# A change to a kernel

A Trainium2 kernel in raw Bass. Each change is traced through the code before it is run; then its result is given, and at the end why.

## The inputs

From the reference program:

~~~python
kernel_name = 'mk_adaln_d1_jaxref_r8_40161d'
_drawn_inputs = setup_inputs
def setup_inputs(seed: int=0):
    np.random.seed(seed)
    _w = jnp.asarray
    def _L0_attn_setup():
        import jax, jax.numpy as jnp
        import numpy as np
        B, L, E, H = (4, 128, 128, 16)
        D = E // H
        SPARSITY = 0.4
        NEG_INF = jnp.float32(-1e+30)
        key = jax.random.key(seed)
        ks = jax.random.split(key, 8)
        s = 0.02
        return {'hidden_states': jax.random.normal(ks[0], (B, L, E), jnp.float32), 'qkv_w': jax.random.normal(ks[1], (3 * E, E), jnp.float32) * s, 'qkv_b': jax.random.normal(ks[2], (3 * E,), jnp.float32) * s, 'r_w1': jax.random.normal(ks[3], (E // 4, E), jnp.float32) * s, 'r_b1': jax.random.normal(ks[4], (E // 4,), jnp.float32) * s, 'r_w2': jax.random.normal(ks[5], (H, E // 4), jnp.float32) * s, 'r_b2': jax.random.normal(ks[6], (H,), jnp.float32) * s}
    _L0_attn_in = _L0_attn_setup()
    def _L0_ffn_setup():
        import jax, jax.numpy as jnp
        import numpy as np
        B, T, D, E = (4, 128, 128, 8)
        HD = 4 * D
        key = jax.random.key(seed)
        k1, k2, k3, k4 = jax.random.split(key, 4)
        std = 0.5 * D ** (-0.5)
        bound = 3.0 ** 0.5 * std
        x = jax.random.normal(k1, (B, T, D), dtype=jnp.float32)
        router_w = jax.random.normal(k2, (E, D), dtype=jnp.float32) * 0.02
        expert_fc = jax.random.uniform(k3, (E, D, HD), dtype=jnp.float32, minval=-bound, maxval=bound)
        expert_proj = jax.random.normal(k4, (E, D, HD), dtype=jnp.float32) * 0.02
        return {'x': x, 'router_w': router_w, 'expert_fc': expert_fc, 'expert_proj': expert_proj}
    _L0_ffn_in = _L0_ffn_setup()
    _L0_c = _w((lambda *s: np.random.randn(*s).astype(np.float32) * 0.05)(1, 128))
    _L0_wmod = _w((lambda *s: np.random.randn(*s).astype(np.float32) * 0.05)(128, 6 * 128) * 128 ** (-0.5))
    _d = {'L0_attn_hidden_states': _L0_attn_in['hidden_states'], 'L0_attn_qkv_w': _L0_attn_in['qkv_w'], 'L0_attn_qkv_b': _L0_attn_in['qkv_b'], 'L0_attn_r_w1': _L0_attn_in['r_w1'], 'L0_attn_r_b1': _L0_attn_in['r_b1'], 'L0_attn_r_w2': _L0_attn_in['r_w2'], 'L0_attn_r_b2': _L0_attn_in['r_b2'], 'L0_ffn_router_w': _L0_ffn_in['router_w'], 'L0_ffn_expert_fc': _L0_ffn_in['expert_fc'], 'L0_ffn_expert_proj': _L0_ffn_in['expert_proj'], 'L0_c': _L0_c, 'L0_wmod': _L0_wmod}
    _x0 = _d['L0_attn_hidden_states']
    _d['L0_attn_hidden_states'] = jax.random.normal(jax.random.fold_in(jax.random.key(seed), 1), (1, 2048, 128), dtype=_x0.dtype)
    del _x0
    return _d
def setup_inputs(seed=0):
    import zlib
    import numpy as np
    out = dict(_drawn_inputs(seed))
    spreads = {}
    factors = {'L0_attn_qkv_w': 8.0,
     'L0_attn_qkv_b': 8.0,
     'L0_attn_r_w1': 8.0,
     'L0_attn_r_b1': 8.0,
     'L0_attn_r_w2': 8.0}
    for name, (base, spread) in spreads.items():
        noise = np.random.default_rng([zlib.crc32(name.encode()), seed]).standard_normal(out[name].shape)
        drawn = base * np.exp(spread * noise) if base else spread * noise
        out[name] = jnp.asarray(drawn.astype(out[name].dtype))
    for name, factor in factors.items():
        out[name] = (out[name] * factor).astype(out[name].dtype)
    return out
~~~

## The kernel

This version passes the check below. Parts that the changes do not touch are left out, as marked.

~~~python
import itertools
from contextlib import ExitStack
import concourse.bass as bass
from concourse import mybir
P = 128
F32 = mybir.dt.float32
BF16 = mybir.dt.bfloat16
FP16 = mybir.dt.float16
I32 = mybir.dt.int32
U32 = mybir.dt.uint32
ALU = mybir.AluOpType
ACT = mybir.ActivationFunctionType
AX = mybir.AxisListType
L = 2048
E = 128
H = 16
D = E // H
KEEP = int(L * 0.4)
NT = L // P
NP = H // 2
RH = E // 4
EPS = 1e-5
REM = KEEP - 6 * P
GAP = P - REM
BLOCKS = 7
SHARED = 3
STEPS = 13
EVEN_ORDER = [0, 1, 2, 4, 5, 6, 3]
ODD_ORDER = [3, 0, 1, 2, 4, 5, 6]
STEP_BLOCK = EVEN_ORDER + ODD_ORDER[1:]
NOT_KEPT = 1023.0
PARTS = 3
KROWS = 6 * D
SROWS = KROWS + PARTS
SUNITS = 64
TURNED = [4, 5, 6, 0, 1, 2]
STEP_COLUMN = [TURNED.index(x) for x in EVEN_ORDER[:6]] + [6] + [7 + TURNED.index(x) for x in ODD_ORDER[1:]]
SCORE_COLS = [[(3 * P, 6 * P + REM), (0, 3 * P)], [(10 * P, 13 * P), (6 * P + GAP, 10 * P)]]
LEAD = 46
UNITS = list(range(SUNITS))
for after, kind in ((60, "turn_k"), (54, "turn_m_even"), (22, "turn_m_odd"), (9, "index"), (5, "turn_o")):
    UNITS.insert(after + 1, kind)
RING = 3
NE = 8
HD = 4 * E
SLOT_TILES = NT + NE
assert len(UNITS) % RING == 0
ROUNDS = 11
CHUNKS = 8
CT = L // CHUNKS
def constants():
    import numpy as np
    p = np.arange(P)
    cols = {}
    cols["ident"] = np.eye(P)
    cols["same_head"] = (p[:, None] % H == p[None, :] % H)
    cols["before"] = (p[:, None] % H == p[None, :] % H) & (p[:, None] // H < p[None, :] // H)
    cols["place"] = np.broadcast_to(p, (P, P))
    u, js = np.arange(NT) // CHUNKS, np.arange(NT) % CHUNKS
    cols["token"] = (CT * js + P * u)[None, :] + p[:, None]
    cols["blocks"] = np.broadcast_to(EVEN_ORDER + ODD_ORDER, (P, 2 * BLOCKS))
    add = np.zeros((P, NP, STEPS))
    for i in range(NP):
        add[:, i, :6] = 2 * i
        add[:, i, 7:] = 2 * i + 1
        add[:, i, 6] = np.where(p < REM, 2 * i, np.where(p >= GAP, 2 * i + 1, 1 << 20))
    cols["row_add"] = add.reshape(P, -1)
    lo = np.where(p % H % 2 == 0, SHARED * P + REM, SHARED * P)
    cols["gap_from"] = lo[:, None]
    holds = ((p < REM) | (p >= GAP))
    cols["holds"] = holds[:, None]
    cols["lower"] = (p[:, None] < p[None, :])
    cols["expert"] = np.broadcast_to(np.repeat(np.arange(NE), NT) - NE, (P, NE * NT))
    cols["slot_tile"] = np.broadcast_to(np.repeat(np.arange(SLOT_TILES), NE), (P, SLOT_TILES * NE))
    st = np.zeros((ROUNDS + 1, 4))
    for r in range(ROUNDS):
        st[r] = np.arange(4) * (2.0 ** -4) * 4.0 ** -r
    cols["steps"] = np.broadcast_to(st.reshape(1, -1), (P, 4 * (ROUNDS + 1)))
    at, n = {}, 0
    for k, v in cols.items():
        at[k] = (n, n + v.shape[1])
        n += v.shape[1]
    table = np.concatenate([np.asarray(v, np.float32) for v in cols.values()], axis=1)
    return np.ascontiguousarray(table), at
def has(i, step):
    return not isinstance(i, int) or 0 <= i + step < NP
def product(engine, factor, i):
    return factor * i if isinstance(i, int) else engine.snap(factor * i)
def build(nc, x, w_q, w_kv, b_q, b_kv, w_r1, b_r1, w_r2, b_r2, c_col, wmod, w_route, w_fc, w_proj, const, out):
    _, at = constants()
    NCONST = const.shape[1]
    q_parts_dram = nc.dram_tensor("q_parts_dram", (H, PARTS, D, L), BF16, kind="Internal").ap()
    kv_dram = nc.dram_tensor("kv_dram", (L * H, 2 * D), F32, kind="Internal").ap()
    slots_dram = nc.dram_tensor("slots_dram", (SLOT_TILES * P, E), F32, kind="Internal").ap()
    y_dram = nc.dram_tensor("y_dram", (SLOT_TILES * P, E), F32, kind="Internal").ap()
    with ExitStack() as ctx:
        def sb(name, shape, dt=F32):
            return ctx.enter_context(nc.sbuf_tensor(name, shape, dt))
        def ps(name, shape, dt=F32):
            return ctx.enter_context(nc.psum_tensor(name, shape, dt))
        def sem(name):
            return ctx.enter_context(nc.semaphore(name))
        X = sb("X", [P, NT, E])
        C = sb("C", [P, NCONST])
        WQ = sb("WQ", [P, E])
        WKV = sb("WKV", [P, 2 * E])
        WR1 = sb("WR1", [P, RH])
        WR2 = sb("WR2", [P, 2, P])
        WMOD = sb("WMOD", [P, 6 * E])
        BQ = sb("BQ", [P, 1])
        BKV = sb("BKV", [1, 2 * E])
# ... lines 112 to 125 left out
        XN = sb("XN", [P, NT, E])
        HT = sb("HT", [P, SLOT_TILES * P])
        H1 = sb("H1", [P, 512])
        R0 = sb("R0", [P, CT])
        R = sb("R", [P, CT])
        QBUF = sb("QBUF", [P, 3 * L + PARTS * L // 2])
        QF = QBUF[:, 0:L]
        QR = QBUF[:, L:3 * L].rearrange("p (a l) -> p a l", a=2)
        QP = QBUF[:, 3 * L:].bitcast(BF16).rearrange("p (a l) -> p a l", a=PARTS)
        WE = QBUF[:, 0:NE * 2 * HD].rearrange("p (n c) -> p n c", n=NE)
        KV = sb("KV", [P, NT, 2 * E])
# ... lines 137 to 142 left out
        GT = sb("GT", [P, CT])
        EQ = sb("EQ", [P, CT])
# ... lines 145 to 150 left out
        ABUF = sb("ABUF", [P, 2 * L])
        rP = sb("rP", [P, NT])
        rA = sb("rA", [P, NT])
        BP = sb("BP", [P, 2, 2, NT * BLOCKS], FP16)
        apart = sb("apart", [P, NT, P], FP16)
        A1 = ABUF[:, :].bitcast(FP16).rearrange("p (b e t q) -> p b e t q", b=2, e=2, t=NT)
        B1 = sb("B1", [P, H, NT, BLOCKS], FP16)
        idx = sb("idx", [P, 2, STEPS], I32)
        G = sb("G", [P, 2, STEPS, 2 * D])
        KR = sb("KR", [P, 2, 2, STEPS, D])
        KS = sb("KS", [P, 2, STEPS, 64], BF16)
        RS = sb("RS", [P, 2, P], BF16)
        VS = sb("VS", [P, 2, STEPS, 32])
        KTM = sb("KTM", [P, 2, STEPS * P], BF16)
        KTE = sb("KTE", [P, 2, STEPS * P], BF16)
        QSM = sb("QSM", [P, 2, L], BF16)
        QSE = sb("QSE", [P, 2, L], BF16)
        identb = sb("identb", [P, P], BF16)
        MXU = sb("MXU", [P, 2, SUNITS])
        NM = sb("NM", [P, 3, 2 * NT])
        SM = sb("SM", [P, 2, PARTS, NT], BF16)
        MT = sb("MT", [PARTS * NT, 2, P], BF16)
        PR = sb("PR", [P, 2, L])
# ... lines 174 to 177 left out
        OS = sb("OS", [P, 512])
        REC = sb("REC", [P, 4, 4, 2])
        AT = sb("AT", [P, NT, E])
# ... lines 181 to 185 left out
        WROUTE = sb("WROUTE", [P, NE])
# ... lines 187 to 189 left out
        LM = sb("LM", [P, 4, NT])
        LE = KTM[:, 0, 0:2 * 6 * P].bitcast(F32).rearrange("p (a c) -> p a c", a=6)
        OH = sb("OH", [P, NE, NT])
        OHB = sb("OHB", [P, NE * NT], BF16)
        TOT = sb("TOT", [P, NE, NT])
        CUM = sb("CUM", [P, 1 + NE * NT])
        EN = sb("EN", [P, 6, NE])
        ENI = sb("ENI", [P, 2, NE], I32)
        SLB = sb("SLB", [P, NE, NT])
        SLC = sb("SLC", [P, NE, NT])
        slotF = sb("slotF", [P, NT])
        slot = sb("slot", [P, NT], I32)
        TE = KTM[:, 1, 0:2 * SLOT_TILES * NE].bitcast(F32).rearrange("p (s e) -> p s e", e=NE)
        TEF = sb("TEF", [P, SLOT_TILES])
        TEI = sb("TEI", [P, SLOT_TILES], I32)
# ... lines 205 to 207 left out
        WB = QSM[:, :, :].bitcast(F32)
        RELU = QSE[:, :, :].bitcast(F32)
        RL, R2 = RELU[:, 0, :].rearrange("p (a c) -> p a c", a=2), RELU[:, 1, :].rearrange("p (a c) -> p a c", a=2)
        WFC, WPROJ = WB[:, :, 0:HD], WB[:, :, HD:]
        YG = XN[:, :, :]
        HS = KV[:, :, :].rearrange("p t c -> p (t c)")[:, 0:SLOT_TILES * P].rearrange("p (t e) -> p t e", e=E)
        H2T = AT[:, :, :].rearrange("p t e -> p (t e)")
        YS = PR[:, :, :].rearrange("p a c -> p (a c)")[:, 0:SLOT_TILES * P].rearrange("p (t e) -> p t e", e=E)
        ST = ps("ST", [P, 2, 1024])
        SC = ps("SC", [P, RING, 512])
        OP = ps("OP", [P, 512])
        MI = SC[:, 2, :]
        def bank(pos):
            return SC[:, pos % RING, :]
        def bank16(pos):
            return SC[:, pos % RING, :].bitcast(BF16)
        def cc(name):
            a, b = at[name]
            return C[:, a:b]
        ident, same_head, before = cc("ident"), cc("same_head"), cc("before")
        token, blocks, row_add, steps = cc("token"), cc("blocks"), cc("row_add"), cc("steps")
# ... lines 229 to 344 left out
        LEAD_UNITS = list(range(36)) + ["turn_m_even"] + list(range(36, LEAD))
        KT1_POS = len(LEAD_UNITS) % RING
        @block.sync
        def _(sp):
# ... lines 349 to 362 left out
            def load_q(dst, i, par, loaded):
                for e in range(2):
                    src = q_parts_dram[bass.ds(2 * i + e, 1), :, :, :].rearrange("h a d l -> (h a d) l")
                    for row, n in ((0, 3), (3, 2), (5, 1)):
                        sp.dma_start(dst[64 * e + D * row:64 * e + D * (row + n), par, :],
                                     src[0:D * n, :]).then_inc(loaded, 16)
            def m_rows(i, par, e):
                sp.wait_ge([mt_even, mt_odd][e], i + 1)
                dst = QSE[64 * e + KROWS:64 * e + SROWS, par, :].rearrange("a (t q) -> a t q", q=P)
                sp.dma_start(dst, MT[:, e, :]).then_inc([mrow_even, mrow_odd][e], 16)
            def feed(i, b):
                if has(i, 1):
                    if has(i, -1):
                        sp.wait_ge(st_filled, 2 * STEPS * i)
                    load_q(QSE, i + 1, 1 - b, [qse_even, qse_odd][1 - b])
                m_rows(i, b, 1)
                if has(i, 2):
                    sp.wait_ge(s_filled, SUNITS * (i + 1))
                    load_q(QSM, i + 2, b, [qsm_even, qsm_odd][b])
                if has(i, 1):
                    m_rows(i + 1, 1 - b, 0)
# ... lines 384 to 387 left out
            feed(0, 0)
            with sp.Fori(1, NP - 4, 2) as i:
                feed(i, 1)
                feed(i + 1, 0)
            for i in range(NP - 3, NP):
                feed(i, i % 2)
            for n, w_part in enumerate((w_fc, w_proj)):
                sp.dma_start(WE[:, :, HD * n:HD * (n + 1)], w_part.rearrange("n p c -> p n c"))\
                    .then_inc(we_in, 16)
# ... lines 397 to 409 left out
        def _(pool):
# ... lines 411 to 439 left out
            def onehot(i, b):
                pool.wait_ge(idx_mm, i - 1)
                pool.wait_ge(prep_ready, i)
                pool.sem_inc(paced, 1)
                nc.gpsimd.tensor_copy(rP[:, :], rF[:, :, bass.ds(2 * i, 1)].rearrange("p t a -> p (t a)"))\
                    .then_inc(places_taken, 1)
                pool.wait_ge(places_taken, i - 1)
                pool.sem_inc(paced, 1)
                for t in range(NT):
                    last = nc.gpsimd.tensor_scalar(A1[:, b, 0, t, :], place16[:, :], rP[:, t:t + 1], None, ALU.is_equal)
                last.then_inc(onehot_ready, 1)
            def gathers(i, b):
                pool.wait_ge(idx_ready, i + 1)
                if has(i, -1):
                    pool.wait_ge(v_ready, i)
                    pool.sem_inc(paced, 1)
                for s in range(STEPS):
                    pool.indirect_dma_start(
                        G[:, b, s, :], None, kv_dram, bass.IndirectOffsetOnAxis(ap=idx[:, b, s:s + 1].bitcast(U32), axis=0),
                        bounds_check=L * H - 1, oob_is_err=False).then_inc(gathered, 16)
            def prep(i, b):
                pool.wait_ge(gathered, 16 * STEPS * (i + 1))
                pool.sem_inc(paced, 1)
                k = G[:, b, :, 0:D]
# ... lines 464 to 466 left out
                def rep(ap, n):
                    return ap.rearrange("p s (a d) -> p s a d", a=1).to_broadcast([P, STEPS, n, D])
                def stack(c, n):
                    return KS[:, b, :, D * c:D * (c + n)].rearrange("p s (a d) -> p s a d", a=n)
                nc.gpsimd.tensor_copy(stack(0, 3), rep(k, 3)).then_inc(k_step, 1)
                pool.wait_ge(k_step, 6 * i + 1)
# ... lines 473 to 490 left out
            def prep_v(i, b):
                pool.wait_ge(prep_ready, i + 1)
                if has(i, -2):
                    pool.wait_ge(pv_done, STEPS * (i - 1))
                    pool.sem_inc(paced, 1)
                nc.gpsimd.tensor_copy(VS[:, b, 0:6, 0:D], G[:, b, 0:6, D:2 * D]).then_inc(v_step, 1)
# ... lines 497 to 513 left out
            def prepare(i, b):
                gathers(i, b)
                prep(i, b)
                if has(i, 1):
                    onehot(i + 1, 1 - b)
                prep_v(i, b)
            with pool.Fori(2, NP - 3, 2) as i:
                prepare(i, 0)
                prepare(i + 1, 1)
            for i in range(NP - 2, NP):
                prepare(i, i % 2)
            pool.wait_ge(gate_ready, 1)
            pool.wait_ge(o_norm, 2 * NP)
            for g in range(4):
                nc.gpsimd.tensor_tensor(GAT[:, 4 * g:4 * g + 4, :], AT[:, 4 * g:4 * g + 4, :],
# ... lines 529 to 541 left out
        def _(act):
# ... lines 543 to 558 left out
            nc.scalar.activation(csig[:, :], ccol[:, :], ACT.Sigmoid).then_inc(silu_ready, 1)
            act.wait_ge(init_dve, 1)
            act.dma_start(slots_dram.rearrange("(t p) e -> p t e", p=P),
                          zeros[:, :].rearrange("p (a e) -> p a e", a=1).to_broadcast([P, SLOT_TILES, E]))\
               .then_inc(slots_zero, 16)
            for g in range(4):
                act.wait_ge(stats_ready, 8 * g + 8)
                nc.scalar.activation(std[:, 4 * g:4 * g + 4], mv[:, 4 * g:4 * g + 4, 1], ACT.Sqrt,
                                     bias=eps[:, 0:1]).then_inc(std_ready, 1)
            act.wait_ge(mod_ready, 2)
            for g in range(4):
                act.wait_ge(xt_done, g + 1)
                nc.scalar.activation(HT[:, 512 * g:512 * g + 512], ST[:, g // 2, 512 * (g % 2):512 * (g % 2) + 512],
                                     ACT.Identity, bias=mod_col[:, 0:1], scale=one_ca[:, 0:1])\
                    .then_inc(ht_ready, 1)
            act.wait_ge(h1_done, 1)
            nc.scalar.activation(H1[:, :], SC[:, 0, :], ACT.Relu, bias=BR1[:, 0:1]).then_inc(h1_ready, 1)
            act.wait_ge(logit_done, 1)
            nc.scalar.activation(R0[:, :], SC[:, 1, 0:CT], ACT.Sigmoid, bias=BR2[:, 0:1]).then_inc(score0, 1)
            act.wait_ge(score0, 1)
            nc.scalar.activation(junk[:, :], R0[:, :], ACT.Sigmoid).then_inc(score0, 1)
            for g in range(4):
                act.wait_ge(q_done, g + 1)
                src = ST[:, g // 2, 512 * (g % 2):512 * (g % 2) + 512]
                nc.scalar.activation(QF[:, 512 * g:512 * g + 512], src, ACT.Identity, bias=BQ[:, 0:1])\
                    .then_inc(q_ready, 1)
                nc.scalar.activation(QP[:, 0, 512 * g:512 * g + 512], src, ACT.Identity, bias=BQ[:, 0:1])\
                    .then_inc(q_ready, 1)
            for n in range(NT // 2):
                act.wait_ge(kv_done, n + 1)
                nc.scalar.activation(KV[:, 2 * n:2 * n + 2, :].rearrange("p t c -> p (t c)"),
                                     [OP[:, :], MI][n % 2], ACT.Copy).then_inc(kv_ready, 1)
            act.wait_ge(qpart_p, 1)
            nc.scalar.activation(QP[:, 1, :], QR[:, 0, :], ACT.Copy).then_inc(qpart_a, 1)
            act.wait_ge(qpart_p, 2)
            nc.scalar.activation(QP[:, 2, :], QR[:, 1, :], ACT.Copy).then_inc(qpart_a, 1)
            def copy_kt(i, b, pos):
                act.wait_ge(ktr_done, i + 1)
                nc.scalar.activation(KTM[64:128, b, 6 * P:13 * P], bank16(pos)[64:128, 0:7 * P], ACT.Copy)\
                    .then_inc(kt_odd, 1)
            def copy_o(i):
                act.wait_ge(pv_done, STEPS * (i + 1))
                if has(i, -1):
                    act.wait_ge(otr_done, i)
                nc.scalar.activation(OS[:, :], OP[:, :], ACT.Copy).then_inc(o_copied, 1)
            KT_STEP = UNITS.index("turn_k") * STEPS // len(UNITS)
            copy_kt(0, 0, 2)
            copy_kt(1, 1, KT1_POS)
            def take_columns(i, b):
                if has(i, -3):
                    act.wait_ge(onehot_odd, i - 2)
                act.wait_ge(idx_mm, i - 1)
                nc.scalar.activation(rA[:, :], rF[:, :, bass.ds(2 * i + 1, 1)].rearrange("p t a -> p (t a)"), ACT.Copy)\
                    .then_inc(rA_ready, 1)
                nc.scalar.activation(BP[:, b, :, :], B1[:, bass.ds(2 * i, 2), :, :].rearrange("p e t c -> p e (t c)"),
                                     ACT.Copy).then_inc(bp_ready, 1)
                act.wait_ge(rA_ready, i - 1)
            def distances(i, b, t):
                nc.scalar.activation(apart[:, t, :], place16[:, :], ACT.Abs, scale=-1.0,
                                     bias=rA[:, t:t + 1]).then_inc(apart_ready, 1)
            def onehot_of_distances(i, b):
                act.wait_ge(apart_ready, NT * (i - 1))
                act.wait_ge(idx_mm, i - 1)
                nc.scalar.activation(A1[:, b, 1, :, :], apart[:, :, :], ACT.Relu, scale=-1.0, bias=ones[:, 0:1])\
                    .then_inc(onehot_odd, 1)
            act.wait_ge(onehot_ready, 4)
            take_columns(2, 0)
            for t in range(NT):
                distances(2, 0, t)
            onehot_of_distances(2, 0)
            def weights(i, b):
                steps_before, halves_before = product(act, STEPS, i), product(act, 2 * STEPS, i)
                for s in range(STEPS):
                    for half in range(2):
                        act.wait_ge(st_filled, halves_before + 2 * s + half + 1)
                        if has(i, -1) or s >= 2:
                            act.wait_ge(pv_done, steps_before + s - 1)
                        nc.scalar.activation(PR[:, (b + s) % 2, 1024 * half:1024 * half + 1024], ST[:, half, :], ACT.Exp,
                                             scale=float(D) ** -0.5).then_inc(exp_done, 1)
                    if s == 0 and has(i, -1):
                        copy_o(i - 1)
                    if has(i, 3):
                        if s == 0:
                            take_columns(i + 3, 1 - b)
                        if 1 <= s <= NT // 2:
                            distances(i + 3, 1 - b, 2 * s - 2)
                            distances(i + 3, 1 - b, 2 * s - 1)
                        if s == NT // 2 + 1:
                            onehot_of_distances(i + 3, 1 - b)
                    if s == KT_STEP and has(i, 2):
                        copy_kt(i + 2, b, UNITS.index("turn_k"))
            weights(0, 0)
            with act.Fori(1, NP - 4, 2) as i:
                weights(i, 1)
                weights(i + 1, 0)
            for i in range(NP - 3, NP):
                weights(i, i % 2)
            copy_o(NP - 1)
            def turned2(g):
                act.wait_ge(xt2_done, g + 1)
                nc.scalar.activation(H2T[:, 512 * g:512 * g + 512], ST[:, g // 2, 512 * (g % 2):512 * (g % 2) + 512],
                                     ACT.Identity, bias=mod_col[:, 3:4], scale=one_cb[:, 0:1])\
                    .then_inc(h2_ready, 1)
# ... lines 662 to 676 left out
            def relu(n, b):
                act.wait_ge(up_done, n + 1)
                if not isinstance(n, int) or n >= 2:
                    act.wait_ge(sq_done, n - 1)
                nc.scalar.activation(RL[:, b, :], SC[:, b, :], ACT.Relu).then_inc(relu_done, 1)
            def y_out_of_psum(n, b):
                act.wait_ge(down_done, n + 1)
                nc.scalar.activation(YS[:, bass.ds(n, 1), :].rearrange("p a e -> p (a e)"), ST[:, b, 0:E], ACT.Copy)\
                    .then_inc(y_ready, 1)
# ... lines 686 to 693 left out
            y_out_of_psum(SLOT_TILES - 1, 1)
        @block.vector
        def _(dve):
            v = nc.vector
            dve.wait_ge(const_in, 16)
            next_step = itertools.count(1).__next__
# ... lines 700 to 733 left out
            dve.wait_ge(dve_step, next_step())
            v.tensor_scalar(gneg[:, :, :].rearrange(g2), g_ps, -1.0, 0.25, ALU.mult, ALU.max).then_inc(dve_step, 1)
            dve.wait_ge(dve_step, next_step())
            v.tensor_tensor(gabs[:, :, :].rearrange(g2), g_ps, gneg[:, :, :].rearrange(g2), ALU.max)\
                .then_inc(dve_step, 1)
            dve.wait_ge(dve_step, next_step())
# ... lines 740 to 754 left out
            dve.wait_ge(score0, 2)
            v.tensor_scalar(R[:, :], junk[:, :], 0.5, None, ALU.max).then_inc(dve_step, 1)
            dve.wait_ge(dve_step, next_step())
            v.tensor_scalar(cand[:, 0, :], steps[:, 0:4], 0.5, None, ALU.add).then_inc(dve_step, 1)
# ... lines 759 to 774 left out
            T = cand[:, ROUNDS, 0:1]
# ... lines 776 to 818 left out
            v.tensor_copy(aF[:, :, :].rearrange("p t h -> p (t h)"), aI[:, :]).then_inc(pos_ready, 1)
            def index(i, b, pos):
                dve.wait_ge(idx_mm, i + 1)
                if has(i, -2):
                    dve.wait_ge(gathered, 16 * STEPS * (i - 1))
                v.scalar_tensor_tensor(idx[:, b, :], bank(pos)[:, 0:STEPS], float(H),
                                       row_add[:, bass.ds(STEPS * i, STEPS)],
                                       ALU.mult, ALU.add).then_inc(idx_ready, 1)
            def maximum(b, u, pos, units_before):
                e, half = u // 32, u % 2
                a, z = SCORE_COLS[e][half]
                dve.wait_ge(s_filled, units_before + u + 1)
                v.tensor_reduce(MXU[:, b, u:u + 1], bank(pos)[:, 0:z - a], AX.X, ALU.max)\
                    .then_inc(s_reduced, 1)
            def split_max(i, b, e):
                k = 5 * (2 * i + e)
                dve.wait_ge(s_reduced, SUNITS * i + 32 * (e + 1))
                v.tensor_reduce(NM[:, 0, 0:NT], MXU[:, b, 32 * e:32 * e + 32].rearrange("p (n two) -> p n two", two=2),
                                AX.X, ALU.max, negate=True).then_inc(m_chain, 1)
                dve.wait_ge(m_chain, k + 1)
                if has(i, -1):
# ... lines 840 to 847 left out
            def copy_mt(i, e, pos):
                dve.wait_ge([mtr_even, mtr_odd][e], i + 1)
                if has(i, -1):
                    dve.wait_ge([mrow_even, mrow_odd][e], 16 * i)
                v.tensor_copy(MT[:, e, :], bank16(pos)[0:PARTS * NT, 0:P]).then_inc([mt_even, mt_odd][e], 1)
            def copy_kt(i, b, pos):
                dve.wait_ge(ktr_done, i + 1)
                v.tensor_copy(KTM[0:64, b, 0:7 * P], bank16(pos)[0:64, 0:7 * P]).then_inc(kt_even, 1)
            def copy_kte(i, b):
                dve.wait_ge(kt_odd, i + 1)
                dve.wait_ge(kt_even, i + 1)
                if has(i, -2):
                    dve.wait_ge(st_filled, 2 * STEPS * (i - 1))
                v.tensor_copy(KTE[:, b, :], KTM[:, b, :]).then_inc(kte_ready, 1)
            def normalize(i, pos):
                dve.wait_ge(otr_done, i + 1)
                t = bank(pos).rearrange("p (b g c) -> p b g c", b=4, g=4)
                if has(i, -1):
                    dve.wait_ge(o_norm, 2 * i)
                v.reciprocal(REC[:, :, :, :], t[:, :, :, D::16]).then_inc(rec_ready, 1)
                dve.wait_ge(rec_ready, i + 1)
                for e in range(2):
                    dst = AT[:, :, bass.ds(2 * D * i + D * e, D)].rearrange("p (g b) d -> p b g d", g=4)
                    v.tensor_tensor(dst, t[:, :, :, 16 * e:16 * e + D],
                                    REC[:, :, :, e:e + 1].to_broadcast([P, 4, 4, D]), ALU.mult)\
                        .then_inc(o_norm, 1)
            def onehot(i, b):
                for e in range(2):
                    for t in range(NT):
                        last = v.tensor_scalar(A1[:, b, e, t, :], place16[:, :], rF[:, t, 2 * i + e:2 * i + e + 1],
                                               None, ALU.is_equal)
                last.then_inc(onehot_ready, 1)
            def columns(h0, h1):
                for h in range(h0, h1):
                    e = h % 2
                    v.tensor_tensor(B0[:, h, :, :], aF[:, :, h:h + 1].to_broadcast([P, NT, BLOCKS]),
                                    blocks[:, BLOCKS * e:BLOCKS * (e + 1)].rearrange("p (a n) -> p a n", a=1)
                                    .to_broadcast([P, NT, BLOCKS]), ALU.is_equal).then_inc(b_parts, 1)
                dve.wait_ge(b_parts, h1)
                last = v.tensor_tensor(B1[:, h0:h1, :, :], B0[:, h0:h1, :, :],
                                       token.rearrange("p (a t b) -> p a t b", a=1, b=1)
                                       .to_broadcast([P, h1 - h0, NT, BLOCKS]), ALU.mult)
                last.then_inc(onehot_ready, 1)
            dve.wait_ge(pos_ready, 3)
            columns(0, 2)
            onehot(0, 0)
            index(0, 0, 0)
            onehot(1, 1)
            columns(2, H)
            index(1, 1, 1)
            copy_kt(0, 0, 2)
            copy_kte(0, 0)
            for n, kind in enumerate(LEAD_UNITS):
                if kind == "turn_m_even":
                    copy_mt(0, 0, n)
                else:
                    if kind == 32:
                        split_max(0, 0, 0)
                    maximum(0, kind, n, 0)
            copy_kt(1, 1, KT1_POS)
            def pair(i, b):
                units = product(dve, SUNITS, i)
                last_pair = not has(i, 1)
                for pos, kind in enumerate(UNITS):
                    if kind == "turn_o":
                        if has(i, -1):
                            normalize(i - 1, pos)
                    elif kind == "index":
                        if has(i, 2):
                            index(i + 2, b, pos)
                    elif kind == "turn_m_odd":
                        copy_mt(i, 1, pos)
                        if not last_pair:
                            copy_kte(i + 1, 1 - b)
                    elif kind == "turn_m_even":
                        if not last_pair:
                            copy_mt(i + 1, 0, pos)
                    elif kind == "turn_k":
                        if has(i, 2):
                            copy_kt(i + 2, b, pos)
                    else:
                        u = LEAD + kind
                        if u < SUNITS:
                            maximum(b, u, pos, units)
                            if u == SUNITS - 1:
                                split_max(i, b, 1)
                        elif not last_pair:
                            maximum(1 - b, u - SUNITS, pos, units + SUNITS)
                            if u - SUNITS == 31:
                                split_max(i + 1, 1 - b, 0)
# ... lines 938 to 945 left out
            def residual_and_stats(g):
                dve.wait_ge(gated, g + 1)
                v.tensor_tensor(X2[:, 4 * g:4 * g + 4, :], GAT[:, 4 * g:4 * g + 4, :], X[:, 4 * g:4 * g + 4, :],
                                ALU.add).then_inc(x2_ready, 1)
                dve.wait_ge(x2_ready, g + 1)
                for t in range(4 * g, 4 * g + 4):
                    v.bn_stats(stats[:, t, :], X2[:, t, :]).then_inc(stats2_ready, 1)
                for t in range(4 * g, 4 * g + 4):
                    dve.wait_ge(stats2_ready, 8 * g + t - 4 * g + 1)
                    v.bn_aggr(mv[:, t, :], stats[:, t, :]).then_inc(stats2_ready, 1)
            def normalize2(g):
                dve.wait_ge(std2_ready, g + 1)
                v.reciprocal(rstd[:, 4 * g:4 * g + 4], std[:, 4 * g:4 * g + 4]).then_inc(tail_step, 1)
                dve.wait_ge(tail_step, next_tail())
                for t in range(4 * g, 4 * g + 4):
                    v.tensor_scalar(XN2[:, t, :], X2[:, t, :], mv[:, t, 0:1], rstd[:, t:t + 1], ALU.subtract,
                                    ALU.mult).then_inc(xn2_ready, 1)
# ... lines 963 to 968 left out
            def te(ap):
                return ap.rearrange("p (t e) -> p t e", e=NE)
            def bc(ap):
                return ap.rearrange("p (t a) -> p t a", a=1).to_broadcast([P, NT, NE])
            LG = OP[:, 0:NT * NE]
            v.tensor_reduce(LM[:, 0, :], te(LG), AX.X, ALU.max).then_inc(tail_dve, 1)
            dve.wait_ge(tail_dve, 1)
            v.tensor_tensor(te(LE[:, 0, :]), te(LG), bc(LM[:, 0, :]), ALU.subtract).then_inc(tail_dve, 1)
# ... lines 977 to 982 left out
            dve.wait_ge(tail_step, next_tail())
            v.tensor_reduce(LM[:, 3, :], te(LE[:, 2, :]), AX.X, ALU.max).then_inc(tail_step, 1)
            dve.wait_ge(tail_step, next_tail())
            v.tensor_tensor(te(LE[:, 3, :]), te(LE[:, 2, :]), bc(LM[:, 3, :]), ALU.is_equal).then_inc(tail_step, 1)
# ... lines 987 to 997 left out
            RANK = OP[:, 0:P]
# ... lines 999 to 1044 left out
            def expert_of(n):
                return dve.value_load(TEI[0:1, bass.ds(n, 1)], min_val=0, max_val=NE - 1)
            def take_fc(n, b, e):
                if not isinstance(n, int) or n >= 2:
                    dve.wait_ge(up_done, n - 1)
                v.tensor_copy(WFC[:, b, :], WE[:, bass.ds(e, 1), 0:HD].rearrange("p a c -> p (a c)"))\
                    .then_inc(fc_ready, 1)
            def take_proj(n, b, e):
                if not isinstance(n, int) or n >= 2:
                    dve.wait_ge(down_done, n - 1)
                v.tensor_copy(WPROJ[:, b, :], WE[:, bass.ds(e, 1), HD:].rearrange("p a c -> p (a c)"))\
                    .then_inc(proj_ready, 1)
            def square(n, b):
                dve.wait_ge(relu_done, n + 1)
                if not isinstance(n, int) or n >= 2:
                    dve.wait_ge(down_done, n - 1)
                v.tensor_tensor(R2[:, b, :], RL[:, b, :], RL[:, b, :], ALU.mult).then_inc(sq_done, 1)
# ... lines 1062 to 1073 left out
            for g in range(4):
# ... lines 1075 to 1079 left out
                v.tensor_tensor(GAT[:, t4, :], H2T.rearrange("p (t e) -> p t e", e=E)[:, t4, :], X2[:, t4, :],
                                ALU.add).then_inc(out_ready, 1)
        @block.tensor
        def _(pe):
            mm = nc.tensor.matmul
            pe.wait_ge(const_in, 16)
            pe.wait_ge(silu_ready, 2)
# ... lines 1087 to 1092 left out
            for g in range(4):
                for t in range(4 * g, 4 * g + 4):
                    pe.wait_ge(xn_ready, t + 1)
                    last = nc.tensor.transpose(ST[:, g // 2, 512 * (g % 2) + P * (t % 4):512 * (g % 2) + P * (t % 4) + P],
                                               XN[:, t, :], ident)
                last.then_inc(xt_done, 1)
# ... lines 1099 to 1110 left out
            def kv(n):
                if n >= 2:
                    pe.wait_ge(kv_ready, n - 1)
                to = [OP[:, :], MI][n % 2]
                for t in range(2):
                    o = to[:, 2 * E * t:2 * E * t + 2 * E]
                    mm(o, ones[0:1, :], BKV[0:1, :], start=True, stop=False)
                    last = mm(o, HT[:, P * (2 * n + t):P * (2 * n + t) + P], WKV[:, :], start=False, stop=True)
                last.then_inc(kv_done, 1)
# ... lines 1120 to 1130 left out
            for u in range(2):
                last = nc.tensor.transpose(MI[:, P * u:P * u + P], W5[:, P * u:P * u + P], ident)
            last.then_inc(pos_done, 1)
            def index_mm(i, b, pos):
                pe.wait_ge(onehot_ready, i + 3 if has(i, -1) else 2)
                if has(i, -2):
                    pe.wait_ge(onehot_odd, i - 1)
                    pe.wait_ge(bp_ready, i - 1)
                for e in range(2):
                    for t in range(NT):
                        cols = BP[:, b, e, BLOCKS * t:BLOCKS * (t + 1)] if has(i, -2) else B1[:, 2 * i + e, t, :]
                        last = mm(bank(pos)[:, 6 * e:6 * e + BLOCKS], A1[:, b, e, t, :], cols,
                                  start=(e == 0 and t == 0), stop=(e == 1 and t == NT - 1), skip_group_check=True)
                last.then_inc(idx_mm, 1)
            def turn_k(i, b, pos):
                pe.wait_ge(prep_ready, i + 1)
                pe.sem_inc(turning, 1)
                for s in range(STEPS):
                    col = STEP_COLUMN[s]
                    if s <= 6:
                        o = bank16(pos)[0:64, P * col:P * col + P]
                        last = nc.tensor.transpose(o, RS[:, b, 0:64] if s == 6 else KS[:, b, s, :], identb[:, :])
                    if s >= 6:
                        o = bank16(pos)[64:128, P * (col - 6):P * (col - 6) + P]
                        last = nc.tensor.transpose(o, RS[:, b, 64:128] if s == 6 else KS[:, b, s, :], identb[:, :])
                last.then_inc(ktr_done, 1)
            def turn_m(i, e, pos):
                pe.wait_ge([m_split_even, m_split_odd][e], i + 1)
                pe.sem_inc(turning, 1)
                nc.tensor.transpose(bank16(pos)[0:PARTS * NT, 0:P], SM[:, e, :, :].rearrange("p a t -> p (a t)"),
                                    identb[:, :]).then_inc([mtr_even, mtr_odd][e], 1)
            def turn_o(i, pos):
                pe.wait_ge(o_copied, i + 1)
                for q in range(4):
                    last = nc.tensor.transpose(bank(pos)[:, P * q:P * q + P], OS[:, P * q:P * q + P], ident)
                last.then_inc(otr_done, 1)
            def score_tile(i, b, u, pos):
                e, qt, half = u // 32, u % 32 // 2, u % 2
                a, z = SCORE_COLS[e][half]
                mm(bank(pos)[:, 0:z - a], QSM[:, b, P * qt:P * qt + P], KTM[:, b, a:z],
                   start=True, stop=True).then_inc(s_filled, 1)
            def free_bank(i, pos, units):
                while True:
                    pos -= RING
                    if pos < 0:
                        i, pos, units = i - 1, pos + len(UNITS), units - SUNITS
                    kind = UNITS[pos]
                    if isinstance(i, int) and i < 0:
                        pe.wait_ge(s_reduced, LEAD - len(UNITS) + pos + 1)
                    elif done(i, kind) or (kind == "turn_o" and not has(i, -1)):
                        continue
                    elif kind == "turn_o":
                        pe.wait_ge(o_norm, 2 * i)
                    elif kind == "index":
                        pe.wait_ge(idx_ready, i + 3)
                    elif kind == "turn_k":
                        pe.wait_ge(kt_odd, i + 3)
                        pe.wait_ge(kt_even, i + 3)
                    elif kind == "turn_m_odd":
                        pe.wait_ge(mt_odd, i + 1)
                    elif kind == "turn_m_even":
                        pe.wait_ge(mt_even, i + 2)
                    else:
                        pe.wait_ge(s_reduced, units + LEAD + kind + 1)
                    return
            def scores(i, b, s, c, halves_before):
                half = c // 2
                n = halves_before + 2 * s + half
                if (has(i, -1) or s >= 1) and c % 2 == 0:
                    pe.wait_ge(exp_done, n - 1)
                col = STEP_COLUMN[s]
                rows = 64 + KROWS if s < 6 else P
                last = mm(ST[:, half, 512 * (c % 2):512 * (c % 2) + 512], KTE[0:rows, b, P * col:P * col + P],
                          QSE[0:rows, b, 512 * c:512 * c + 512], start=True, stop=True)
                if c % 2:
                    last.then_inc(st_filled, 1)
            def weigh_v(i, b, s, halves_before):
                pe.wait_ge(exp_done, halves_before + 2 * s + 2)
                if s == 0:
                    pe.wait_ge(v_ready, i + 1)
                    if has(i, -1):
                        pe.wait_ge(o_copied, i)
                for g in range(4):
                    last = mm(OP[32 * g:32 * g + 32, :], VS[:, b, s, :], PR[:, (b + s) % 2, 512 * g:512 * g + 512],
                              start=(s == 0), stop=(s == STEPS - 1))
                last.then_inc(pv_done, 1)
            def done(i, kind):
                if kind in ("index", "turn_k"):
                    return not has(i, 2)
                if kind == "turn_m_odd" or kind == "turn_o":
                    return False
                return not has(i, 1) and (kind == "turn_m_even" or LEAD + kind >= SUNITS)
            def unit(i, b, pos, units):
                kind = UNITS[pos]
                last_pair = not has(i, 1)
                if done(i, kind):
                    return
                free_bank(i, pos, units)
                if kind == "turn_o":
                    if has(i, -1):
                        turn_o(i - 1, pos)
                elif kind == "index":
                    if has(i, 2):
                        index_mm(i + 2, b, pos)
                elif kind == "turn_k":
                    if has(i, 2):
                        turn_k(i + 2, b, pos)
                elif kind == "turn_m_odd":
                    turn_m(i, 1, pos)
                elif kind == "turn_m_even":
                    if not last_pair:
                        turn_m(i + 1, 0, pos)
                else:
                    u = LEAD + kind
                    if u < SUNITS:
                        score_tile(i, b, u, pos)
                    elif not last_pair:
                        if u == SUNITS:
                            pe.wait_ge([qsm_even, qsm_odd][1 - b], 48 * (i + b) + 96)
                            pe.wait_ge(kt_odd, i + 2)
                            pe.wait_ge(kt_even, i + 2)
                        score_tile(i + 1, 1 - b, u - SUNITS, pos)
            index_mm(0, 0, 0)
            pe.wait_ge(pos_ready, 3)
            index_mm(1, 1, 1)
            turn_k(0, 0, 2)
            pe.wait_ge(kt_odd, 1)
            pe.wait_ge(kt_even, 1)
            pe.wait_ge(idx_ready, 2)
            pe.wait_ge(qsm_even, 16 * 6)
            for n, kind in enumerate(LEAD_UNITS):
                if n >= RING:
                    before_it = LEAD_UNITS[n - RING]
                    if before_it == "turn_m_even":
                        pe.wait_ge(mt_even, 1)
                    else:
                        pe.wait_ge(s_reduced, before_it + 1)
                if kind == "turn_m_even":
                    turn_m(0, 0, n)
                else:
                    score_tile(0, 0, kind, n)
            pe.wait_ge(s_reduced, LEAD)
            turn_k(1, 1, KT1_POS)
            pe.wait_ge(kt_odd, 2)
            pe.wait_ge(kt_even, 2)
            def pair(i, b):
                units, halves_before = product(pe, SUNITS, i), product(pe, 2 * STEPS, i)
                pe.wait_ge(kte_ready, i + 1)
                pe.wait_ge([qse_even, qse_odd][b], 48 * (i - b) + 96)
                pe.wait_ge(mrow_even, 16 * (i + 1))
                if not has(i, -1):
                    pe.wait_ge(init_dve, 1)
                at_unit = 0
                for s in range(STEPS):
                    if s == 6:
                        pe.wait_ge(mrow_odd, 16 * (i + 1))
                    pieces = [("scores", c) for c in range(4)] + ([("weigh", s - 1)] if s else [])
                    upto = len(UNITS) * (s + 1) // STEPS
                    n_units = upto - at_unit
                    for n, (piece, arg) in enumerate(pieces):
                        if piece == "scores":
                            scores(i, b, s, arg, halves_before)
                        else:
                            weigh_v(i, b, arg, halves_before)
                        stop = upto if n == len(pieces) - 1 else at_unit + 1
                        while at_unit < stop:
                            unit(i, b, at_unit, units)
                            at_unit += 1
                weigh_v(i, b, STEPS - 1, halves_before)
            pair(0, 0)
            with pe.Fori(1, NP - 4, 2) as i:
                pair(i, 1)
                pair(i + 1, 0)
            for i in range(NP - 3, NP):
                pair(i, i % 2)
            pe.wait_ge(s_reduced, SUNITS * NP)
            pe.wait_ge(o_norm, 2 * (NP - 1))
            pe.wait_ge(mt_odd, NP)
            turn_o(NP - 1, 0)
            for g in range(4):
                for t in range(4 * g, 4 * g + 4):
                    pe.wait_ge(xn2_ready, t + 1)
                    c0 = 512 * (g % 2) + P * (t % 4)
                    last = nc.tensor.transpose(ST[:, g // 2, c0:c0 + P], XN2[:, t, :], ident)
                last.then_inc(xt2_done, 1)
            for t in range(NT):
                pe.wait_ge(h2_ready, t // 4 + 1)
                last = mm(OP[:, NE * t:NE * t + NE], H2T[:, P * t:P * t + P], WROUTE[:, :], start=True, stop=True)
            last.then_inc(route_done, 1)
            pe.wait_ge(oh_ready, 1)
            mm(OP[:, 0:P], lowerb[:, :], OHB[:, :], start=True, stop=True)
            mm(OP[:, P:2 * P], onesb[:, :], OHB[:, :], start=True, stop=True).then_inc(rank_done, 1)
            pe.wait_ge(slots_in, 16)
            for q in range((SLOT_TILES + 3) // 4):
                if q >= 2:
                    pe.wait_ge(hst_ready, q - 1)
                for t in range(4 * q, min(4 * q + 4, SLOT_TILES)):
                    c0 = P * (t % 4)
                    last = nc.tensor.transpose(ST[:, q % 2, c0:c0 + P], HS[:, t, :], ident)
                last.then_inc(hst_done, 1)
            pe.wait_ge(hst_ready, (SLOT_TILES + 3) // 4)
            def up(n, b):
                pe.wait_ge(fc_ready, n + 1)
                if not isinstance(n, int) or n >= 2:
                    pe.wait_ge(relu_done, n - 1)
                for c in range(4):
                    last = mm(SC[:, b, P * c:P * c + P], WFC[:, b, P * c:P * c + P], HT[:, bass.ds(n * P, P)],
                              start=True, stop=True)
                last.then_inc(up_done, 1)
            def down(n, b):
                pe.wait_ge(proj_ready, n + 1)
                pe.wait_ge(sq_done, n + 1)
                if not isinstance(n, int) or n >= 2:
                    pe.wait_ge(y_ready, n - 1)
                for c in range(4):
                    last = mm(ST[:, b, 0:E], R2[:, b, P * c:P * c + P], WPROJ[:, b, P * c:P * c + P],
                              start=(c == 0), stop=(c == 3))
                last.then_inc(down_done, 1)
            pe.wait_ge(o_norm, 2 * NP)
            up(0, 0)
            up(1, 1)
# ... lines 1352 to 1358 left out
def kernel(**inputs):
# ... lines 1360 to 1366 left out
    arrays = {
# ... lines 1368 to 1373 left out
        "b_r1": np.tile(g["L0_attn_r_b1"], 4).reshape(P, 1),
        "w_r2": g["L0_attn_r_w2"].T,
        "b_r2": np.tile(g["L0_attn_r_b2"], CHUNKS).reshape(P, 1),
# ... lines 1377 to 1386 left out
    args = [nc.dram_tensor(k, a.shape, mybir.dt.from_np(a.dtype), kind="ExternalInput").ap() for k, a in arrays.items()]
    args.append(nc.dram_tensor("out_0", (1, L, E), F32, kind="ExternalOutput").ap())
    build(nc, *args)
    r = run_bass_kernel_spmd(nc, [arrays], core_ids=[0])
    return r.results[0]["out_0"]
~~~

## The check

Each version is built for the chip and then run in the instruction-level simulator with its race detector on. The run must end, and the outputs must be finite and agree with the reference within bounds. A version can fail by a data race, a semaphore race, a deadlock, NaN or inf, wrong values, a read of memory that it has not written, or a refusal by the build. The simulator fills memory that was never written with NaN and refuses most reads of bytes that still belong to an earlier tile.

## Change 1, to the kernel above

~~~diff
--- before.py
+++ after.py
@@ -41,6 +41,34 @@
 for after, kind in ((60, "turn_k"), (54, "turn_m_even"), (22, "turn_m_odd"), (9, "index"), (5, "turn_o")):
     UNITS.insert(after + 1, kind)
 RING = 3
+TENSOR_COST = {"turn_o": 0.45, "index": 0.9, "turn_k": 0.8, "turn_m_odd": 0.1, "turn_m_even": 0.1, "scores": 0.22,
+               "weigh": 0.95}
+VECTOR_COST = {"turn_o": 1.3, "index": 0.3, "turn_k": 0.7, "turn_m_odd": 1.0, "turn_m_even": 0.3}
+SCORE_COST = (0.17, 0.5)
+SPLIT_COST = 1.3
+HANDOVER = 0.2
+def order_of_pair():
+    pieces = [(s, x) for s in range(STEPS) for x in [0, 1, 2, 3] + (["weigh"] if s else [])]
+    order, unit, now, vector, read = [], 0, 0.0, 0.0, []
+    while pieces or unit < len(UNITS):
+        free = read[unit - RING] + HANDOVER if unit >= RING else 0.0
+        share = len(UNITS) * (1 - len(pieces) / (5 * STEPS - 1))
+        if unit < len(UNITS) and (not pieces or (now >= free and unit < share + AHEAD)):
+            kind = UNITS[unit]
+            tensor, vec = (TENSOR_COST[kind], VECTOR_COST[kind]) if isinstance(kind, str) else SCORE_COST
+            if kind in (SUNITS - 1 - LEAD, SUNITS + 31 - LEAD):
+                vec += SPLIT_COST
+            now = max(now, free) + tensor
+            vector = max(vector, now + HANDOVER) + vec
+            read.append(vector)
+            order.append(("unit", unit))
+            unit += 1
+        else:
+            s, x = pieces.pop(0)
+            now += TENSOR_COST["weigh" if x == "weigh" else "scores"]
+            order.append((s, x))
+    return order
+AHEAD = 4
 NE = 8
 HD = 4 * E
 SLOT_TILES = NT + NE
@@ -1280,22 +1308,16 @@
                 pe.wait_ge(mrow_even, 16 * (i + 1))
                 if not has(i, -1):
                     pe.wait_ge(init_dve, 1)
-                at_unit = 0
-                for s in range(STEPS):
-                    if s == 6:
+                for s, x in order_of_pair():
+                    if s == "unit":
+                        unit(i, b, x, units)
+                        continue
+                    if (s, x) == (6, 0):
                         pe.wait_ge(mrow_odd, 16 * (i + 1))
-                    pieces = [("scores", c) for c in range(4)] + ([("weigh", s - 1)] if s else [])
-                    upto = len(UNITS) * (s + 1) // STEPS
-                    n_units = upto - at_unit
-                    for n, (piece, arg) in enumerate(pieces):
-                        if piece == "scores":
-                            scores(i, b, s, arg, halves_before)
-                        else:
-                            weigh_v(i, b, arg, halves_before)
-                        stop = upto if n == len(pieces) - 1 else at_unit + 1
-                        while at_unit < stop:
-                            unit(i, b, at_unit, units)
-                            at_unit += 1
+                    if x == "weigh":
+                        weigh_v(i, b, s - 1, halves_before)
+                    else:
+                        scores(i, b, s, x, halves_before)
                 weigh_v(i, b, STEPS - 1, halves_before)
             pair(0, 0)
             with pe.Fori(1, NP - 4, 2) as i:
~~~

### Trace

1. Diff, in order.
 - Hunk 1 adds cost constants, `order_of_pair()` and `AHEAD = 4`. It touches no memory. The returned list mixes `("unit", n)` with `(s, x)` pieces.
 - Hunk 2 replaces the tensor-queue interleave in `pair`. It covers `unit` (SC banks; `s_filled`, `idx_mm`, `ktr_done`, `mtr_*`, `otr_done`), `scores` (ST, `st_filled`) and `weigh_v` (OP, `pv_done`). The `mrow_odd` wait stays in front of piece (6, 0).

2. Names. `AHEAD` is a module global defined after the function but before any call, so it resolves. `SUNITS`, `LEAD`, `UNITS` and `RING` exist. The weigh piece at step s calls `weigh_v(i, b, s - 1, ...)`, as before, and the final `weigh_v(STEPS - 1)` remains. The pieces number 52 + 12 = 64 = 5*13-1, so the share runs from 0 to 69. No operand changes.

3. Positions in UNITS, with inserts made from high to low: turn_o 6, index 11, turn_m_odd 25, turn_m_even 58, turn_k 65; length 69. Kind 17 (u = 63, with the split cost) is at 19 and kind 18 is at 20. Unit order, scores order and weigh order each stay the same. The bank rotation in `free_bank` therefore holds, and only the relative order of units and pieces moves.

4. Which pieces and units need each other?
 - turn_o (6) waits `o_copied, i + 1` for i-1. `copy_o(i - 1)` runs after both exps of step 0, so (0,3) must come before unit 6.
 - Unit 68 calls `free_bank`, which lands on position 65 and waits `kt_odd, i + 3`. The ScalarE `copy_kt` sits at KT_STEP = 65*13//69 = 12, after the step-12 exps, so (12,3) must come before unit 68.
 - Piece (6,0) waits `mrow_odd, 16 * (i + 1)`. That chain is `m_rows(i, b, 1)` <- `mt_odd` <- `copy_mt(i, 1, pos)` <- `mtr_odd` <- `turn_m(i, 1, pos)`. So unit 25 must come before (6,0).
 The old loop had 69*5//13 = 26 units issued by the end of step 4, so unit 25 came well before step 6.

5. Run of `order_of_pair`, where a unit may go when now >= read[unit-3] + 0.2.
 - Units 0, 1, 2: now 0.17, 0.34, 0.51; reads 0.87, 1.37, 1.87.
 - Unit 3 needs 1.07. Pieces (0,0), (0,1), (0,2) bring now to 1.17; unit 3: now 1.34, read 2.37.
 - Unit 4 needs 1.57. (0,3) gives 1.56 and (1,0) gives 1.78; unit 4: 1.95, read 2.87.
 - (1,1) 2.17; unit 5: 2.34, read 3.37.
 - Unit 6 needs 2.57. (1,2) 2.56, (1,3) 2.78; unit 6: 3.23, read 3.43 + 1.3 = 4.73.
 Thus (0,3) precedes turn_o, and that first need is met.

6. Continuing.
 - Unit 7: 3.40, read 5.23. (1,weigh) 4.35; unit 8: 4.52, read 5.73.
 - (2,0), (2,1) 4.96; unit 9: 5.13, read 6.23. (2,2), (2,3) 5.57; unit 10: 5.74, read 6.73.
 - (2,weigh) 6.69; unit 11 (index): 7.59, read 7.79 + 0.3 = 8.09.
 - Units 12, 13: 7.76, 7.93; reads 8.59, 9.09.
 - (3,0), (3,1) 8.37; unit 14: 8.54, read 9.59. (3,2), (3,3) 8.98; unit 15: 9.15, read 10.09.
 - Unit 16 needs 9.29, so (3,weigh) goes: 10.10. Units 16, 17, 18: 10.27, 10.44, 10.61; reads 10.97, 11.47, 11.97.
 - Unit 19 needs 11.17. (4,0), (4,1), (4,2) 11.27; unit 19: 11.44, read 11.97 + 1.8 = 13.77.
 - (4,3) 11.66, (4,weigh) 12.61; units 20, 21: 12.78, 12.95; reads 14.27, 14.77.
 - Unit 22 needs 13.97. (5,0) to (5,3) give 13.83, then (5,weigh) gives 14.78. Unit 22: 14.95, read max(14.77, 15.15) + 0.5 = 15.65.
 - Units 23, 24 need 14.47 and 14.97; now becomes 15.12, then 15.29.
 - Unit 25 needs 15.65 + 0.2 = 15.85, and now is 15.29. The condition fails, so the next piece is popped: (6, 0).

7. Is the near tie trustworthy? The total can be rebuilt from sums. 29 pieces cost 24*0.22 + 5*0.95 = 10.03. Units 0 to 24 cost 23*0.17 + 0.45 + 0.9 = 5.26. The sum is 15.29. read[22] is at least 13.77 + 3*0.5 = 15.27, even without the late start, so unit 25 needs at least 15.47. Both bounds exceed 15.29 by 0.18 or more, far above float rounding. The close comparison 11.66 against 11.67 only moves unit 20 by a piece; the vector side is then saturated from read[19] = 13.77, so the conclusion does not change. The share bound is 69*29/64 + 4 = 35, which does not limit unit 25.

8. Effect at i = 0. The tensor queue reaches (6,0) and executes `pe.wait_ge(mrow_odd, 16)`, with unit 25, `turn_m(0, 1, 25)`, later in the same queue. Could `mrow_odd` reach 16 some other way? Its increment is in `m_rows(0, 0, 1)` of `feed(0, 0)`, behind `sp.wait_ge(mt_odd, 1)`. `mt_odd` comes from VectorE `copy_mt(0, 1, 25)`, which waits `mtr_odd` >= 1. `mtr_odd` is raised only by the transpose in `turn_m(0, 1, ...)`. The lead units hold only the even one. The Trainium skill's TensorE page says its queue pulls only LDWEIGHTS ahead and that matmuls stay in program order, so the later transpose cannot jump the wait, and the wait stalls the instruction stream in any case. The cycle tensor -> sync -> vector -> tensor is closed.

9. Do the left-out parts matter? Parts of the sync block, `split_max`, `prep` and `prep_v` are not printed. The printed chain needs none of them: `split_max(0, 0, 1)` raises the semaphore that gates `turn_m(0, 1, 25)`, which is never reached.

10. Remaining place: unit 68 against (12,3). The hang in pair 0 comes first, so this order is never exercised and is left unranked.

11. Could a race show earlier? Before (6,0) in pair 0, each score tile still passes `free_bank`, ST reuse still waits `exp_done, n - 1`, and OP is used only by weigh_v. VS and PR reads wait `v_ready` and `exp_done`. In pair 0 no shared region loses a wait through the new interleave, since each wait is in its helper or stays in front of the pieces it guards, as in `pair`.

12. Weighing. The one fault found is certain on every schedule, because the order is fixed when the kernel is built: TensorE waits for `mrow_odd` in front of (6,0) while the transpose that leads to it is queued behind. The forecast is a deadlock in the first pair, whether the build or the simulator reports it.

Verdict before the run: it deadlocks (chance of passing: 2 in 100).

### Result

The version deadlocked.

~~~text
DeadlockException: Deadlock detected!
simulate(): machine quiescent with 6 timeline(s) still parked — deadlock:
  Core 0: PE waits for SP, SP waits for DVE, DVE waits for PE.
  The program has branches, so an instruction said to be still to come may never run.
  Core 0: PE is stuck at I-4544 (EventSemaphore, just before kernel.py:1231): mrow_odd (Sem168) is 0 and must be >= 16. SP I-97 (DMACopy, kernel.py:400) would add 16, but SP is stuck at it; 5 more instructions would add to it.
  Core 0: SP is stuck at I-97 (DMACopy, kernel.py:400): mt_odd (Sem166) is 0 and must be >= 1. DVE I-2515 (TensorCopy, kernel.py:880) would add 1, but DVE is stuck at it; 5 more instructions would add to it.
  Core 0: DVE is stuck at I-2515 (TensorCopy, kernel.py:880): mtr_odd (Sem164) is 0 and must be >= 1. PE I-4552 (Matmult, kernel.py:1188) would add 1, but comes 5 instructions after I-4544, where PE is stuck; 5 more instructions would add to it.
  Core 0: PL is stuck at I-587 (EventSemaphore, just before kernel.py:524): pv_done (Sem171) is 5 and must be >= 13. PE I-4558 (Matmult, kernel.py:1242) would add 1, but comes 10 instructions after I-4544, where PE is stuck; 72 more instructions would add to it.
  Core 0: ACT is stuck at I-1181 (EventSemaphore, just before kernel.py:664): st_filled (Sem169) is 12 and must be >= 13. PE I-4546 (Matmult, kernel.py:1231) would add 1, but comes 2 instructions after I-4544, where PE is stuck; 143 more instructions would add to it.
~~~

## Trying a fix

Steps 5 and 8 hold. The message shows their cycle: TensorE needs mrow_odd 16, sync needs mt_odd 1, VectorE needs mtr_odd 1, and I-4552 follows I-4544. The greedy test must place turn_m_odd before (6, 0); step 4's other two orders need guards too.

~~~diff
--- before.py
+++ after.py
@@ -54,5 +54,8 @@
         free = read[unit - RING] + HANDOVER if unit >= RING else 0.0
         share = len(UNITS) * (1 - len(pieces) / (5 * STEPS - 1))
-        if unit < len(UNITS) and (not pieces or (now >= free and unit < share + AHEAD)):
+        due = pieces[:1] == [(6, 0)] and unit <= UNITS.index("turn_m_odd")
+        held = (unit >= UNITS.index("turn_o") and (0, 3) in pieces) or \
+            (unit >= UNITS.index("turn_k") + RING and (STEPS - 1, 3) in pieces)
+        if unit < len(UNITS) and (not pieces or due or (not held and now >= free and unit < share + AHEAD)):
             kind = UNITS[unit]
             tensor, vec = (TENSOR_COST[kind], VECTOR_COST[kind]) if isinstance(kind, str) else SCORE_COST
~~~

Unit 25 is now issued before the mrow_odd wait in every pair. Unit 68 can no longer precede (12, 3): with four pieces left its share bound, 68.69, would have allowed that, while kt_odd needs ScalarE past step 12. Popping pieces always releases a held unit, so the builder ends. Bank, ST and OP waits travel with their helpers. A left-out wait that relies on the old interleave remains the main risk, and looks unlikely. Chance of passing: 90 in 100.

The patched version passed the check.

The run confirms that the patched version passes the check; it was not run on a chip. The `due` clause cures the fault. By the model (6, 0) and its `mrow_odd` wait follow unit 25 at once. "step 4's other two orders need guards too" is too strong: step 5 already has (0,3) before unit 6. No run tested either `held` guard alone. `KT_STEP` still follows the old even spread and could be derived from the new order.

## Why change 1 failed

The rule, from the code and the message, is that a wait cannot be met by an instruction queued behind it on the same engine. The Trainium skill's TensorE page keeps matmuls in program order, so a chip would hang too. Before the change, the even spread `len(UNITS) * (s + 1) // STEPS` put `turn_m_odd` ahead of step 6; the cost model states no such dependency, and its greedy test put (6, 0) first.

The trace in hindsight. The forecast was right. Steps 6 and 8 decided it, and both hold. Recounted, positions 6, 11, 25, 58, 65, the 26 units of the old loop and the bound 15.47 all hold. Step 7 goes wrong in calling the vector side saturated from read[19]: by step 6 it waits for the tensor side at unit 22 (14.77 against 15.15). The bound does not need that claim. Step 9 was right that the unprinted lines do not matter to this deadlock. The order of unit 68 against (12, 3), left unranked in step 10, stays open for the failing version, which hangs before it gets there; the patched version fixes that order with a guard.

To carry over. When the issue order of one engine's queue changes, by a cost model or otherwise, work the new order out and check that each instruction that a wait on that queue needs, through other engines too, comes before that wait.
